# A change to a kernel

A Trainium2 kernel in raw Bass. Each change is traced through the code before it is run; then its result is given, and at the end why.

## The inputs

From the reference program:

~~~python
kernel_name = 'mk_seq_preln_d2_jaxref_r8_6cd992'
~~~

The reference program's inputs, by name, type and shape:

~~~text
L0_attn_hidden_states: float32 [4, 512, 256]
L0_attn_W_DKV_w: float32 [64, 256]
L0_attn_W_DKV_b: float32 [64]
L0_attn_W_UK_w: float32 [2048, 64]
L0_attn_W_UK_b: float32 [2048]
L0_attn_W_UV_w: float32 [2048, 64]
L0_attn_W_UV_b: float32 [2048]
L0_attn_W_KR_w: float32 [64, 128]
L0_attn_W_KR_b: float32 [64]
L0_attn_W_DQ_w: float32 [192, 256]
L0_attn_W_DQ_b: float32 [192]
L0_attn_W_UQ_w: float32 [2048, 192]
L0_attn_W_UQ_b: float32 [2048]
L0_attn_W_QR_w: float32 [64, 128]
L0_attn_W_QR_b: float32 [64]
L0_attn_W_O_w: float32 [256, 2048]
L0_attn_W_O_b: float32 [256]
L0_ffn_router_w: float32 [64, 256]
L0_ffn_gate_up_proj: float32 [64, 128, 256]
L0_ffn_down_proj: float32 [64, 256, 64]
L0_ffn_shared_gate_w: float32 [64, 256]
L0_ffn_shared_up_w: float32 [64, 256]
L0_ffn_shared_down_w: float32 [256, 64]
L0_ffn_shared_expert_gate_w: float32 [1, 256]
L1_attn_W_qkv: float32 [256, 768]
L1_attn_W_o: float32 [256, 256]
L1_ffn_Wg: float32 [256, 8]
L1_ffn_w1: float32 [8, 256, 1024]
L1_ffn_w2: float32 [8, 1024, 256]
~~~

## The kernel

This version passes the check below. Parts that the changes do not touch are left out, as marked.

~~~python
from contextlib import ExitStack
import numpy as np
import concourse.bass as bass
import concourse.mybir as mybir
from concourse.alu_op_type import AluOpType as ALU
F32 = mybir.dt.float32
F32R = mybir.dt.float32r
U32 = mybir.dt.uint32
ACT = mybir.ActivationFunctionType
AX = mybir.AxisListType
P = 128
B, S, D = 4, 512, 256
NT = B * S // P
QT = S // P
DC = D // P
# ... lines 16 to 21 stand in the diff
HG = 4
NG = H1 // HG
SLOT = 32
E1, F1 = 8, 1024
CAP = 640
CT = CAP // P
NEG = -1.0e30
CREDIT = 16
def done(n):
    return n + 1 + CREDIT
def reuse(n, depth):
    return n - depth + 1 + CREDIT
def credit(eng, *sems):
    for s in sems:
        eng.sem_inc(s, CREDIT)
def phase_semaphores(nc, ctx, prefix=""):
# ... lines 38 to 42 left out
    def sem(name):
        taken.append(nc.alloc_semaphore(prefix + name))
        return taken[-1]
    return sem
def identity_matrix(pool, ident, made):
    pool.memset(ident[:, :], 0.0).then_inc(made, 1)
# ... lines 49 to 51 left out
class Norm:
    def __init__(self, nc, ctx, name, x, ident, ps_t, eps):
        sb = lambda n, s: ctx.enter_context(nc.sbuf_tensor(f"{name}_{n}", s, F32))
        sem = phase_semaphores(nc, ctx, name + "_")
        self.x, self.ident, self.ps_t, self.eps = x, ident, ps_t, eps
# ... lines 57 to 68 left out
        self.turned = sem("turned")
        self.xnT_done = sem("xnT_done")
        self.used = sem("used")
        self.copied = sem("copied")
    def vector_stats(self, dve):
# ... lines 74 to 79 left out
        dve.reciprocal(self.rstd[:, :], self.std[:, :]).then_inc(self.rstd_done, 1)
        dve.wait_ge(self.rstd_done, 1)
    def scalar_std(self, act):
        act.wait_ge(self.meanvar_done, NT)
        act.activation(self.std[:, :], self.meanvar[:, :, 1], ACT.Sqrt,
                       bias=self.eps[:, 0:1]).then_inc(self.std_done, 1)
    def vector_tile(self, dve, t, u, copied=False):
        dve.wait_ge(self.turned, reuse(t, 2))
        if copied:
            dve.wait_ge(self.copied, reuse(t, 2))
        dve.tensor_scalar(self.xn[:, u, :], self.x[:, t, :], self.meanvar[:, t, 0:1],
                          self.rstd[:, bass.ts(t, 1)], ALU.subtract, ALU.mult).then_inc(self.xn_done, 1)
    def tensor_turn(self, pe, t, u):
# ... lines 93 to 97 left out
        m.then_inc(self.turned, 1)
    def scalar_tile(self, act, t, u, copied=False):
        act.wait_ge(self.turned, done(t))
        if copied:
            act.wait_ge(self.copied, reuse(t, 2))
# ... lines 103 to 105 left out
def tiles(eng, step):
    with eng.Fori(0, NT // 2) as tt:
        for u in range(2):
            step(2 * tt + u, u)
def ahead(eng, first, second):
    first(0, 0)
    with eng.Fori(0, NT // 2 - 1) as tt:
        for u in range(2):
            first(2 * tt + u + 1, 1 - u)
            second(2 * tt + u, u)
# ... lines 116 to 122 stand in the diff
        w_dkv = sb("w_dkv", [P, DC, KV])
        w_dq = sb("w_dq", [P, DC, QC])
        b_dkv_row = sb("b_dkv_row", [1, KV])
        b_dkv_col = sb("b_dkv_col", [KV, 1])
        b_dq = sb("b_dq", [P, 2])
        w_uq = sb("w_uq", [P, H0, QC + 1])
        w_uk = sb("w_uk", [P, H0, KA])
        w_uv = sb("w_uv", [P, H0, KA])
        w_o = sb("w_o", [P, H0, D])
        b_o = sb("b_o", [1, D])
        ones_row = sb("ones_row", [1, P])
        norm = Norm(nc, ctx, "n1", x, ident, banks[0:2], eps)
        ps_cq, ps_a, ps_c = banks[2:4], banks[4:6], banks[6:8]
        x_loaded, small_loaded, uqk_loaded, uvo_loaded = (
# ... lines 137 to 143 stand in the diff
                xv = ins["hidden"].rearrange("b (t p) d -> p (b t) d", p=P)
                for g in range(4):
                    sp.dma_start(x[:, 4 * g:4 * g + 4, :], xv[:, 4 * g:4 * g + 4, :]).then_inc(x_loaded, 16)
                sp.dma_start(w_uq[:, :, :], ins["w_uq"].rearrange("(h p) k -> p h k", p=P)).then_inc(uqk_loaded, 16)
                sp.dma_start(w_uk[:, :, :], ins["w_uk"].rearrange("(h p) k -> p h k", p=P)).then_inc(uqk_loaded, 16)
            @block.scalar
            def _(act):
                small = [(w_dkv[:, :, :], ins["w_dkv"].rearrange("(c p) k -> p c k", p=P)),
                         (w_dq[:, :, :], ins["w_dq"].rearrange("(c p) k -> p c k", p=P)),
                         (b_dkv_row[:, :], ins["b_dkv"].rearrange("(a k) -> a k", a=1)),
                         (b_dkv_col[:, :], ins["b_dkv"].rearrange("(k a) -> k a", a=1)),
                         (b_dq[:, 0:1], ins["b_dq"][0:P].rearrange("(k a) -> k a", a=1)),
                         (b_dq[0:QC - P, 1:2], ins["b_dq"][P:QC].rearrange("(k a) -> k a", a=1)),
                         (b_o[:, :], ins["b_o"].rearrange("(a k) -> a k", a=1))]
                for to, of in small:
                    act.dma_start(to, of).then_inc(small_loaded, 16)
# ... lines 160 to 169 stand in the diff
                    act.mul(A_all[:, 2 * j:2 * j + 2, 0, :], v[:, :, 0, :], scale).then_inc(a_out, 1)
                    act.mul(A_all[0:KA, 2 * j:2 * j + 2, 1, :], v[0:KA, :, 1, :], scale).then_inc(a_out, 1)
                act.wait_ge(small_loaded, 16 * 7)
                def step(t, u):
                    norm.scalar_tile(act, t, u)
                def latents(t, u):
                    act.wait_ge(norm.used, done(t))
                    m = ps_cq[u]
                    act.activation(cqT[:, 0, bass.ts(t, P)], m[:, 0:P], ACT.Identity, bias=b_dq[:, 0:1])
                    act.activation(cqT[0:QC - P, 1, bass.ts(t, P)], m[0:QC - P, P:2 * P], ACT.Identity,
                                   bias=b_dq[0:QC - P, 1:2]).then_inc(cq_out, 1)
# ... lines 181 to 187 stand in the diff
                identity_matrix(pool, ident, made)
# ... lines 189 to 195 stand in the diff
                for j in range(H0 // 2):
                    dve.wait_ge(n_mm, j + 1)
                    dve.tensor_copy(N_all[:, j, :], ps_a[j % 2][:, 0:D]).then_inc(n_out, 1)
                dve.wait_ge(n_mm, H0 // 2 + 1)
                dve.tensor_copy(bias_out[:, :], ps_a[0][0:1, 0:D]).then_inc(n_out, 1)
# ... lines 201 to 209 stand in the diff
                credit(pe, norm.turned, norm.used)
                pe.wait_ge(uqk_loaded, 32)
                for j in range(H0 // 2):
                    if j >= 2:
                        pe.wait_ge(a_out, 2 * (j - 1))
                    v = ps_a[j % 2][:, 0:4 * KA].rearrange("p (h c k) -> p h c k", h=2, c=2)
# ... lines 216 to 222 left out
                pe.wait_ge(a_out, H0)
                for j in range(H0 // 2):
                    if j >= 2:
                        pe.wait_ge(n_out, j - 1)
                    for i in range(2):
                        h = 2 * j + i
                        m = pe.matmul(ps_a[j % 2][i * KV:(i + 1) * KV, 0:D], w_uv[:, h, 0:KV], w_o[:, h, :],
                                      start=True, stop=True)
# ... lines 231 to 237 stand in the diff
                pe.wait_ge(made, 2)
                def latents(t, u):
                    pe.wait_ge(norm.xnT_done, done(t))
                    pe.wait_ge(c_out, reuse(t, 2))
                    pe.wait_ge(cq_out, reuse(t, 2))
                    m, mq = ps_c[u], ps_cq[u]
                    xs = norm.xnT
                    for c in range(DC):
                        pe.matmul(m[:, 0:KV], xs[:, u, c, :], w_dkv[:, c, :], start=(c == 0), stop=False)
                    pe.matmul(m[:, 0:KV], ones_row[:, :], b_dkv_row[:, :], start=False, stop=True)
                    for to, w in ((m[0:KV, KV:KV + P], w_dkv[:, :, :]), (mq[:, 0:P], w_dq[:, :, 0:P]),
                                  (mq[0:QC - P, P:2 * P], w_dq[:, :, P:QC])):
                        for c in range(DC):
# ... lines 251 to 283 stand in the diff
                sp.wait_ge(zero_set, 1)
                for e in range(E1):
                    sp.dma_start(dispatched[e * CAP:(e + 1) * CAP, :].rearrange("(p r) d -> p (r d)", p=P),
                                 zeros[:, :]).then_inc(cleared, 16)
# ... lines 288 to 422 stand in the diff
        sem = phase_semaphores(nc, ctx, name + "_")
        W = chunks * P
        rows = sb("rows", [P, 2, W])
        turned_rows = sb("turned_rows", [P, 2, W])
        ones_row = sb("ones_row", [1, P])
        half = min(W, 512)
        wide = W > 512
        ps_t = [[psum[:, (2 * u + i) * 512:(2 * u + i) * 512 + half] for i in range(1 + wide)] for u in range(2)]
        ps_o = [psum[:, (4 + u) * 512:(4 + u) * 512 + D] for u in range(2)]
        ones_set, staged, turned = sem("ones_set"), sem("staged"), sem("turned")
        copied, copied_right, projected, added = sem("copied"), sem("copied_right"), sem("projected"), sem("added")
        with nc.Block() as block:
            @block.gpsimd
            def _(pool):
                credit(pool, staged)
                pool.memset(ones_row[:, :], 1.0).then_inc(ones_set, 1)
                def stage(t, u):
                    pool.wait_ge(turned, reuse(t, 2))
                    pool.tensor_copy(rows[:, u, :], mixes[:, t, :]).then_inc(staged, 1)
                tiles(pool, stage)
            @block.tensor
            def _(pe):
                credit(pe, turned, projected)
                pe.wait_ge(ones_set, 1)
                def turn(t, u):
                    pe.wait_ge(staged, done(t))
                    pe.wait_ge(copied, reuse(t, 2))
# ... lines 450 to 454 left out
                    m.then_inc(turned, 1)
                def project(t, u):
                    pe.wait_ge(copied, done(t))
                    if wide:
                        pe.wait_ge(copied_right, done(t))
                    pe.wait_ge(added, reuse(t, 2))
# ... lines 461 to 465 left out
                    m.then_inc(projected, 1)
                ahead(pe, turn, project)
            @block.scalar
            def _(act):
                credit(act, copied)
                def copy(t, u):
                    act.wait_ge(turned, done(t))
                    act.wait_ge(projected, reuse(t, 2))
                    act.copy(turned_rows[:, u, 0:half], ps_t[u][0]).then_inc(copied, 1)
                tiles(act, copy)
            @block.vector
            def _(dve):
                credit(dve, copied_right, added)
                def copy(t, u):
                    if wide:
                        dve.wait_ge(turned, done(t))
                        dve.wait_ge(projected, reuse(t, 2))
                        dve.tensor_copy(turned_rows[:, u, half:W], ps_t[u][1]).then_inc(copied_right, 1)
                def add(t, u):
                    dve.wait_ge(projected, done(t))
                    dve.tensor_tensor(x[:, t, :], ps_o[u], x[:, t, :], ALU.add).then_inc(added, 1)
                ahead(dve, copy, add)
def experts_prepare(nc, x, ident, eps, banks, xT_hi, xT_lo, comb_dram, ins):
    with ExitStack() as ctx:
        sb = lambda n, s: ctx.enter_context(nc.sbuf_tensor(n, s, F32))
        sem = phase_semaphores(nc, ctx, "experts_prepare_")
# ... lines 492 to 503 left out
        w_loaded, hi_done = sem("w_loaded"), sem("hi_done")
# ... lines 505 to 507 left out
        with nc.Block() as block:
            @block.sync
            def _(sp):
                sp.dma_start(w_r[:, :, :], ins["w_router"].rearrange("(c p) k -> p c k", p=P)).then_inc(w_loaded, 16)
                sp.wait_ge(combT_done, NT // 4)
                sp.dma_start(comb_dram[:, :], combT[:, :]).then_inc(stored, 16)
                sp.wait_ge(stored, 16)
            @block.gpsimd
            def _(pool):
                credit(pool, norm.copied)
                def copy(t, u):
                    pool.wait_ge(norm.xnT_done, done(t))
                    pool.tensor_copy(xT_hi[:, :, bass.ts(t, P)], norm.xnT[:, u, :, :]).then_inc(hi_done, 1)
                    pool.wait_ge(hi_done, t + 1)
                    pool.tensor_tensor(xT_lo[:, :, bass.ts(t, P)], norm.xnT[:, u, :, :],
                                       xT_hi[:, :, bass.ts(t, P)].bitcast(F32), ALU.subtract).then_inc(norm.copied, 1)
# ... lines 524 to 583 left out
def experts(nc, x, psum, xT_hi, xT_lo, comb_dram, ins):
    with ExitStack() as ctx:
        sb = lambda n, s, d=F32: ctx.enter_context(nc.sbuf_tensor(n, s, d))
        sem = phase_semaphores(nc, ctx, "experts_")
        PR = 4
        TURNS = E0 // 2 // PR
        UNITS = PR * B
        GU = 2 * DC * P
# ... lines 592 to 601 left out
        ps_u = [psum[:, (2 + u) * 512:(3 + u) * 512] for u in range(2)]
        ps_o = [psum[:, (4 + 2 * u) * 512:(6 + 2 * u) * 512] for u in range(2)]
# ... lines 604 to 608 left out
        hi_done, lo_done = sem("hi_done"), sem("lo_done")
        down_done, added = sem("down_done"), sem("added")
        def unit(g, k):
            return B + g * UNITS + k
        def split(g, p):
            return 1 + g * PR + p
# ... lines 615 to 714 left out
                def high(n, u, v):
                    act.wait_ge(hidden_done, done(n))
                    act.wait_ge(down_done, reuse(n, 4))
                    act.copy(hidden_hi[:, v, :], hidden[:, u, :]).then_inc(hi_done, 1)
# ... lines 719 to 752 left out
                def low(n, p):
                    pool.wait_ge(w_hi_done, done(n))
                    pool.tensor_tensor(w_lo[:, p, :], w_raw[:, p, :], w_hi[:, p, :].bitcast(F32),
                                       ALU.subtract).then_inc(w_split, 1)
# ... lines 757 to 761 left out
                def turn(g, last):
                    split_at = splits_in_turn(g, last, lambda g, p, used: low(split(g, p), p))
                    for k in range(UNITS):
                        scale(unit(g, k), k % 2, k % 4, 2 * (g * (UNITS // 4) + k // 4 + 2))
                        split_at(k)
# ... lines 767 to 776 left out
                def low(n, u, v):
                    dve.wait_ge(hi_done, done(n))
                    dve.tensor_tensor(hidden_lo[:, v, :], hidden[:, u, :], hidden_hi[:, v, :].bitcast(F32),
                                      ALU.subtract).then_inc(lo_done, 1)
                def add(n, b):
                    dve.wait_ge(down_done, done(n))
                    xb = x[:, b * QT:(b + 1) * QT, :].rearrange("p t d -> p (t d)")
                    dve.tensor_tensor(xb, ps_o[b % 2], xb, ALU.add).then_inc(added, 1)
# ... lines 785 to 807 left out
        sb = lambda n, s, d=F32: ctx.enter_context(nc.sbuf_tensor(n, s, d))
        sem = phase_semaphores(nc, ctx, "alibi_prepare_")
# ... lines 810 to 817 left out
            def _(sp):
                sp.dma_start(w_v[:, :, :], ins["w_v"].rearrange("(c p) k -> p c k", p=P)).then_inc(w_loaded, 16)
                sp.dma_start(w_out[:, :, :], ins["w_out1"].rearrange("(c p) k -> p c k", p=P)).then_inc(w_out_loaded, 16)
                sp.wait_ge(w_out_loaded, 16)
# ... lines 822 to 830 left out
                def copy(t, u):
                    pool.wait_ge(norm.xnT_done, done(t))
                    pool.tensor_copy(xT[:, :, bass.ts(t, P)], norm.xnT[:, u, :, :]).then_inc(norm.copied, 1)
                tiles(pool, copy)
            @block.scalar
            def _(act):
                credit(act, norm.xnT_done)
                norm.scalar_std(act)
                tiles(act, lambda t, u: norm.scalar_tile(act, t, u, copied=True))
# ... lines 840 to 863 left out
def alibi_attention(nc, ident, banks, xT, v_all, biases, Y_all, ins):
    with ExitStack() as ctx:
        sb = lambda n, s, d=F32: ctx.enter_context(nc.sbuf_tensor(n, s, d))
        sem = phase_semaphores(nc, ctx, "alibi_")
        GU = QT * HG
        UNITS = NG * GU
# ... lines 870 to 877 left out
        neg_max = sb("neg_max1", [P, UNITS])
        probs = sb("probs1", [P, 2, S])
        probsT = sb("probsT1", [P, 2, S])
        yT = sb("yT", [P, S])
        recip = sb("recip1", [P, GU, 1])
        carrier = sb("carrier", [1, UNITS])
        ps_s, ps_t, ps_yT, ps_q, ps_k = banks[0:3], banks[3:5], banks[5], banks[6], banks[7]
        mix = ps_q.rearrange("p (n k) -> p n k", n=GU)
        w_loaded, padded, v_staged = sem("w_loaded"), sem("padded"), sem("v_staged")
        q_made, k_made, q_hi_out, k_masked_out = sem("q_made"), sem("k_made"), sem("q_hi_out"), sem("k_masked_out")
        q_out, k_out = sem("q_out"), sem("k_out")
        scored, maxed, exped, turned = sem("scored"), sem("maxed"), sem("exped"), sem("turned")
        copied = [sem("copied_even"), sem("copied_odd")]
        mixed, yT_out, turned_back, recips, normed = (
            sem(n) for n in ("mixed", "yT_out", "turned_back", "recips", "normed"))
        scale = 1.0 / float(np.sqrt(HD1))
        def unit(b, k):
            return b * UNITS + k
        def pair(b, k):
            return b * (UNITS // 2) + k // 2
        def group(b, g):
            return b * NG + g
        def head(k):
            return k // GU * HG + k % HG
# ... lines 902 to 907 left out
            def _(sp):
                sp.dma_start(w_qk[:, :, :, :, :], ins["w_qk"].rearrange("g a (c p) m -> p g a c m", p=P)).then_inc(w_loaded, 16)
                sp.dma_start(lo_rows[:, :], ins["lo_rows"]).then_inc(w_loaded, 16)
# ... lines 911 to 924 left out
                def queries(b, g):
                    pe.wait_ge(normed, reuse(group(b, g), 2) if g else reuse(group(b, g), 1))
                    for c in range(DC):
                        m = pe.matmul(ps_q, w_qk[:, g, 0, c, :], xT[:, c, bass.ts(b, S)],
                                      start=(c == 0), stop=(c == DC - 1))
                    m.then_inc(q_made, 1)
# ... lines 931 to 1008 left out
                def copy(b, k):
                    n = unit(b, k)
                    act.wait_ge(turned, done(n))
                    act.wait_ge(mixed, reuse(n, 2))
                    act.copy(probsT[:, k % 2, 0:keys(k)], ps_t[k % 2][:, 0:keys(k)]).then_inc(copied[1], 1)
# ... lines 1014 to 1055 left out
                def copy(b, k):
                    n = unit(b, k)
                    dve.wait_ge(turned, done(n))
                    dve.wait_ge(mixed, reuse(n, 2))
                    dve.tensor_copy(probsT[:, k % 2, 0:keys(k)], ps_t[k % 2][:, 0:keys(k)]).then_inc(copied[0], 1)
# ... lines 1061 to 1089 left out
        sb = lambda n, s, d=F32: ctx.enter_context(nc.sbuf_tensor(n, s, d))
        sem = phase_semaphores(nc, ctx, "capacity_route_")
# ... lines 1092 to 1102 left out
        both = sb("both", [P, NT, E1])
        earlier = sb("earlier", [P, P])
        ones = sb("ones", [P, P])
        before = sb("before", [P, NT, E1])
# ... lines 1107 to 1115 left out
        topped, step, counted, exped, sent = sem("topped"), sem("step"), sem("counted"), sem("exped"), sem("sent")
        with nc.Block() as block:
            @block.sync
            def _(sp):
                sp.dma_start(w_g[:, :, :], ins["w_g"].rearrange("(c p) k -> p c k", p=P)).then_inc(w_loaded, 16)
# ... lines 1121 to 1129 left out
                def copy(t, u):
                    pool.wait_ge(norm.xn_done, done(t))
                    pool.tensor_copy(xn_all[:, t, :], norm.xn[:, u, :]).then_inc(norm.copied, 1)
# ... lines 1133 to 1142 left out
            def _(act):
                credit(act, norm.xnT_done)
                norm.scalar_std(act)
                tiles(act, lambda t, u: norm.scalar_tile(act, t, u))
                act.wait_ge(step, 1)
                act.activation(shifted[:, :, :], shifted[:, :, :], ACT.Exp).then_inc(exped, 1)
# ... lines 1149 to 1234 left out
def capacity_experts(nc, ident, banks, dispatched, returned, ins):
    with ExitStack() as ctx:
        sb = lambda n, s: ctx.enter_context(nc.sbuf_tensor(n, s, F32))
        sem = phase_semaphores(nc, ctx, "capacity_")
# ... lines 1239 to 1246 left out
        ps_t, ps_h, ps_o = banks[0:2], banks[2:6], banks[6:8]
# ... lines 1248 to 1251 left out
        turned, rowsT_done, up_done = sem("turned"), sem("rowsT_done"), sem("up_done")
# ... lines 1253 to 1257 left out
        with nc.Block() as block:
# ... lines 1259 to 1282 left out
            def _(pe):
# ... lines 1284 to 1317 left out
                def turn(e, ee, u):
                    turn_rows(e, ee, u)
                    up(e, ee, u)
                    down(e, ee, u)
                turns(pe, turn)
            @block.scalar
            def _(act):
                credit(act, relu_left)
                def turn(e, ee, u):
# ... lines 1327 to 1333 left out
            def _(dve):
                credit(dve, rowsT_done, relu_right, out_done)
                def turn(e, ee, u):
# ... lines 1337 to 1356 left out
def combine(nc, x, returned, slots, gates, out):
    with ExitStack() as ctx:
        sem = phase_semaphores(nc, ctx, "combine_")
        first = ctx.enter_context(nc.sbuf_tensor("first", [P, NT, D], F32))
# ... lines 1361 to 1363 left out
        half, summed, stored = sem("half"), sem("summed"), sem("stored")
        with nc.Block() as block:
# ... lines 1366 to 1376 left out
            def _(dve):
                for t in range(NT):
                    dve.wait_ge(fetched[0][t % RING], 16 * (t // RING + 1))
                    dve.scalar_tensor_tensor(out=x[:, t, :], in0=first[:, t, :], scalar=gates[:, 0, t:t + 1],
                                             in1=x[:, t, :], op0=ALU.mult, op1=ALU.add).then_inc(half, 1)
                    dve.wait_ge(half, t + 1)
                    dve.wait_ge(fetched[1][t % RING], 16 * (t // RING + 1))
                    dve.scalar_tensor_tensor(out=x[:, t, :], in0=second[:, t, :], scalar=gates[:, 1, t:t + 1],
                                             in1=x[:, t, :], op0=ALU.mult, op1=ALU.add).then_inc(summed, 1)
            @block.sync
            def _(sp):
                outv = out.rearrange("b (t p) d -> p (b t) d", p=P)
                for g in range(NT // 2):
                    sp.wait_ge(summed, 2 * g + 2)
                    sp.dma_start(outv[:, 2 * g:2 * g + 2, :], x[:, 2 * g:2 * g + 2, :]).then_inc(stored, 16)
                sp.wait_ge(stored, 16 * (NT // 2))
def two_layers(nc, ins, out):
    with ExitStack() as ctx:
        sb = lambda n, s, d=F32: ctx.enter_context(nc.sbuf_tensor(n, s, d))
        x = sb("x", [P, NT, D])
        ident = sb("ident", [P, P])
        eps = sb("eps", [P, 1])
        psum = ctx.enter_context(nc.psum_tensor("psum", [P, 8 * 512], F32))
        banks = [psum[:, k * 512:(k + 1) * 512] for k in range(8)]
        comb_dram = nc.dram_tensor("comb_dram", [E0 + 2, NT * P], F32, kind="Internal").ap()
# ... lines 1402 to 1419 stand in the diff
            experts(nc, x, psum, xT_hi, xT_lo, comb_dram, ins)
        with ExitStack() as alibi:
            sl = lambda n, s: alibi.enter_context(nc.sbuf_tensor(n, s, F32))
            xT = sl("xT1", [P, DC, B * S])
            v_all = sl("v_all", [P, NT, D])
            biases = sl("biases", [P, H1, S])
# ... lines 1426 to 1435 left out
def layout(**w):
    a = {n: np.asarray(v) for n, v in w.items()}
    at, f0 = "L0_attn_", "L0_ffn_"
# ... lines 1439 to 1459 left out
def kernel(**inputs):
# ... lines 1461 to 1464 left out
    ins = {n: nc.dram_tensor("in_" + n, a.shape, mybir.dt.from_np(a.dtype), kind="ExternalInput").ap()
# ... lines 1466 to 1470 left out
~~~

## The check

Each version is built for the chip and then run in the instruction-level simulator with its race detector on. The run must end, and the outputs must be finite and agree with the reference within bounds. A version can fail by a data race, a semaphore race, a deadlock, NaN or inf, wrong values, a read of memory that it has not written, or a refusal by the build. The simulator fills memory that was never written with NaN and refuses most reads of bytes that still belong to an earlier tile.

## Change 1, to the kernel above

~~~diff
--- before.py
+++ after.py
@@ -16,6 +16,7 @@
 EPS = 1e-5
 H0, HD0, KV, QC = 16, 128, 64, 192
 KA = KV + 1
+SPLIT = 97
 E0, I0 = 64, 64
 TOP0 = 8
 H1, HD1 = 16, 16
@@ -116,7 +117,7 @@
     first(NT - 1, 1)
     second(NT - 2, 0)
     second(NT - 1, 1)
-def latent_prepare(nc, x, ident, eps, banks, c_aug, cT, cqT, A_all, N_all, bias_out, ins):
+def latent_prepare(nc, x, ident, eps, banks, c_rows, c_first, c_second, cqT, A_all, N_all, bias_out, ins):
     with ExitStack() as ctx:
         sb = lambda n, s: ctx.enter_context(nc.sbuf_tensor(n, s, F32))
         sem = phase_semaphores(nc, ctx, "latent_prepare_")
@@ -137,7 +138,7 @@
             sem(n) for n in ("x_loaded", "small_loaded", "uqk_loaded", "uvo_loaded"))
         made, consts = sem("made"), sem("consts")
         a_mm, a_out, n_mm, n_out = (sem(n) for n in ("a_mm", "a_out", "n_mm", "n_out"))
-        c_out, cq_out = sem("c_out"), sem("cq_out")
+        zeroed, c_hi_done, c_out, cq_out = sem("zeroed"), sem("c_hi_done"), sem("c_out"), sem("cq_out")
         with nc.Block() as block:
             @block.sync
             def _(sp):
@@ -160,10 +161,10 @@
                 act.dma_start(w_uv[:, :, :], ins["w_uv"].rearrange("(h p) k -> p h k", p=P)).then_inc(uvo_loaded, 16)
                 act.dma_start(w_o[:, :, :], ins["w_o"].rearrange("(h p) k -> p h k", p=P)).then_inc(uvo_loaded, 16)
                 credit(act, norm.xnT_done, cq_out)
-                act.wait_ge(consts, 3)
+                act.wait_ge(consts, 2)
                 norm.scalar_std(act)
                 scale = float(1.0 / np.sqrt(np.float32(HD0)))
-                act.wait_ge(consts, 4)
+                act.wait_ge(consts, 3)
                 for j in range(H0 // 2):
                     act.wait_ge(a_mm, j + 1)
                     v = ps_a[j % 2][:, 0:4 * KA].rearrange("p (h c k) -> p h c k", h=2, c=2)
@@ -181,7 +182,6 @@
                 ahead(act, step, latents)
             @block.gpsimd
             def _(pool):
-                pool.memset(c_aug[:, :, KV:KA], 1.0).then_inc(consts, 1)
                 pool.memset(ones_row[:, :], 1.0).then_inc(consts, 1)
                 pool.memset(eps[:, :], EPS).then_inc(consts, 1)
                 pool.memset(A_all[:, :, :, :], 0.0).then_inc(consts, 1)
@@ -189,7 +189,10 @@
             @block.vector
             def _(dve):
                 credit(dve, norm.xn_done, c_out)
-                dve.memset(cT[KV:KA, :], 1.0)
+                dve.memset(c_first[KV:SPLIT, :].bitcast(F32), 0.0).then_inc(zeroed, 1)
+                dve.wait_ge(zeroed, 1)
+                dve.memset(c_first[KV:KA, :].bitcast(F32), 1.0)
+                dve.memset(c_first[SPLIT - 1:SPLIT, :].bitcast(F32), 1.0)
                 dve.memset(cqT[QC - P:QC - P + 1, 1, :], 1.0)
                 dve.wait_ge(x_loaded, 64)
                 norm.vector_stats(dve)
@@ -201,9 +204,14 @@
                 def latents(t, u):
                     dve.wait_ge(norm.used, done(t))
                     m = ps_c[u]
-                    dve.tensor_copy(c_aug[:, t, 0:KV], m[:, 0:KV])
-                    dve.tensor_scalar(cT[0:KV, bass.ts(t, P)], m[0:KV, KV:KV + P], b_dkv_col[:, 0:1],
-                                      None, ALU.add).then_inc(c_out, 1)
+                    dve.tensor_scalar(c_first[0:KV, bass.ts(t, P)], m[0:KV, KV:KV + P], b_dkv_col[:, 0:1],
+                                      None, ALU.add).then_inc(c_hi_done, 1)
+                    dve.tensor_copy(c_rows[:, t, :], m[:, 0:KV])
+                    dve.wait_ge(c_hi_done, t + 1)
+                    dve.tensor_copy(c_second[0:KV, bass.ts(t, P)], c_first[0:KV, bass.ts(t, P)].bitcast(F32))
+                    dve.scalar_tensor_tensor(c_second[KV:2 * KV, bass.ts(t, P)], m[0:KV, KV:KV + P],
+                                             b_dkv_col[:, 0:1], c_first[0:KV, bass.ts(t, P)].bitcast(F32),
+                                             ALU.add, ALU.subtract).then_inc(c_out, 1)
                 ahead(dve, lambda t, u: norm.vector_tile(dve, t, u), latents)
             @block.tensor
             def _(pe):
@@ -231,7 +239,7 @@
                     m.then_inc(n_mm, 1)
                 pe.wait_ge(n_out, H0 // 2)
                 pe.wait_ge(small_loaded, 16 * 7)
-                pe.wait_ge(consts, 4)
+                pe.wait_ge(consts, 1)
                 for h in range(H0):
                     pe.matmul(ps_a[0][0:1, 0:D], w_uv[:, h, KV:KA], w_o[:, h, :], start=(h == 0), stop=False)
                 pe.matmul(ps_a[0][0:1, 0:D], ones_row[:, 0:1], b_o[:, :], start=False, stop=True).then_inc(n_mm, 1)
@@ -251,33 +259,41 @@
                             mm = pe.matmul(to, w[:, c, :], xs[:, u, c, :], start=(c == 0), stop=(c == DC - 1))
                     mm.then_inc(norm.used, 1)
                 ahead(pe, lambda t, u: norm.tensor_turn(pe, t, u), latents)
-def latent_attention(nc, ident, banks, c_aug, cT, cqT, A_all, U_all, dispatched):
+def latent_attention(nc, ident, banks, c_rows, c_first, c_second, cqT, A_all, UT_all, dispatched):
     with ExitStack() as ctx:
-        sb = lambda n, s: ctx.enter_context(nc.sbuf_tensor(n, s, F32))
+        sb = lambda n, s, d=F32: ctx.enter_context(nc.sbuf_tensor(n, s, d))
         sem = phase_semaphores(nc, ctx, "latent_")
+        HU = 2 * P
         A_now = sb("A_now", [P, 2, KA])
-        q_now = sb("q_now", [KA, S])
-        neg_max = sb("neg_max", [P, QT])
+        q_raw = sb("q_raw", [KA, S])
+        q_first = sb("q_first", [SPLIT, 2, S], F32R)
+        q_second = sb("q_second", [P, 2, S], F32R)
+        c_hi = sb("c_hi", [P, QT, P], F32R)
+        c_lo = sb("c_lo", [P, QT, KV], F32R)
+        neg_max = sb("neg_max", [P, 2 * QT])
         probs = sb("probs", [P, 2, S])
-        probsT = sb("probsT", [P, 2, S])
-        recip = sb("recip", [P, QT, 1])
-        ps_s, ps_t, ps_u, ps_q = banks[0:4], banks[4:6], banks[6], banks[7]
-        mix = ps_u[:, 0:QT * KA].rearrange("p (q k) -> p q k", q=QT)
-        A_staged, q_made, q_out = sem("A_staged"), sem("q_made"), sem("q_out")
+        probsT_hi = sb("probsT_hi", [P, 2, QT, HU], F32R)
+        probsT_lo = sb("probsT_lo", [P, 2, QT, HU], F32R)
+        recip = sb("recip", [KV, S])
+        c_now = sb("c_now", [P, QT, KV])
+        zeros = sb("zeros", [P, CT * D])
+        ps_s, ps_t, ps_u, ps_q = banks[0:2], banks[2:4], banks[4:6], banks[6:8]
+        A_staged, q_made, q_out, q_split = sem("A_staged"), sem("q_made"), sem("q_out"), sem("q_split")
+        bias_split = sem("bias_split")
+        filled, c_now_done, c_hi_done, c_staged = sem("filled"), sem("c_now_done"), sem("c_hi_done"), sem("c_staged")
         scored, maxed, exped, turned = sem("scored"), sem("maxed"), sem("exped"), sem("turned")
-        copied = [sem("copied_even"), sem("copied_odd")]
+        hi_done, lo_done = sem("hi_done"), sem("lo_done")
         mixed, normed, recips = sem("mixed"), sem("normed"), sem("recips")
-        zeros = sb("zeros", [P, CT * D])
         zero_set, cleared = sem("zero_set"), sem("cleared")
-        def heads(eng, b, head):
-            head(b, 0, True, False)
-            with eng.Fori(1, H0 - 1) as h:
-                head(b, h, False, False)
-            head(b, H0 - 1, False, True)
+        def pairs(eng, b, pair):
+            pair(b, 0, True, False)
+            with eng.Fori(1, H0 // 2 - 1) as j:
+                pair(b, 2 * j, False, False)
+            pair(b, H0 - 2, False, True)
         def unit(b, h, q):
             return (b * H0 + h) * QT + q
-        def pair(b, h, q):
-            return (b * H0 + h) * (QT // 2) + q // 2
+        def half(b, h, i):
+            return (b * H0 + h) * 2 + i
         with nc.Block() as block:
             @block.sync
             def _(sp):
@@ -288,135 +304,223 @@
                 sp.wait_ge(cleared, 16 * E1)
             @block.gpsimd
             def _(pool):
-                credit(pool, A_staged)
+                credit(pool, A_staged, q_split, c_now_done, c_staged)
+                def stage(m, h):
+                    pool.wait_ge(q_made, reuse(m, 1))
+                    pool.tensor_copy(A_now[:, :, :], A_all[:, bass.ds(h, 1), :, :]
+                                     .rearrange("p a c k -> p (a c) k")).then_inc(A_staged, 1)
+                def split(m, u):
+                    pool.wait_ge(q_out, done(m))
+                    pool.tensor_tensor(q_second[0:KV, u, :], q_raw[0:KV, :], q_first[0:KV, u, :].bitcast(F32),
+                                       ALU.subtract).then_inc(q_split, 1)
+                def stage_c(b):
+                    pool.wait_ge(mixed, reuse(half(b, 0, 0), 1))
+                    pool.tensor_copy(c_now[:, :, :], c_rows[:, bass.ts(b, QT), :]).then_inc(c_now_done, 1)
+                    pool.wait_ge(c_hi_done, done(b))
+                    pool.tensor_tensor(c_lo[:, :, :], c_now[:, :, :], c_hi[:, :, 0:KV].bitcast(F32),
+                                       ALU.subtract).then_inc(c_staged, 1)
+                pool.wait_ge(filled, 1)
+                stage(0, 0)
                 pool.memset(zeros[:, :], 0.0).then_inc(zero_set, 1)
                 with pool.Fori(0, B) as b:
-                    with pool.Fori(0, H0) as h:
-                        m = b * H0 + h
-                        pool.wait_ge(q_made, reuse(m, 1))
-                        pool.tensor_copy(A_now[:, :, :], A_all[:, h, :, :]).then_inc(A_staged, 1)
+                    stage_c(b)
+                    with pool.Fori(0, H0 // 2) as j:
+                        for u in range(2):
+                            h = 2 * j + u
+                            stage(b * H0 + h + 1, (h + 1) % H0)
+                            split(b * H0 + h, u)
             @block.tensor
             def _(pe):
                 credit(pe, q_made, scored, turned, mixed)
-                def queries(b, h):
+                def queries(b, h, u):
                     m = b * H0 + h
                     pe.wait_ge(A_staged, done(m))
-                    pe.wait_ge(q_out, reuse(m, 1))
-                    pe.matmul(ps_q[0:KA, :], A_now[:, 0, :], cqT[:, 0, bass.ts(b, S)], start=True, stop=False)
-                    pe.matmul(ps_q[0:KA, :], A_now[0:KA, 1, :], cqT[0:KA, 1, bass.ts(b, S)],
+                    pe.wait_ge(q_out, reuse(m, 2))
+                    pe.matmul(ps_q[u][0:KA, :], A_now[:, 0, :], cqT[:, 0, bass.ts(b, S)], start=True, stop=False)
+                    pe.matmul(ps_q[u][0:KA, :], A_now[0:KA, 1, :], cqT[0:KA, 1, bass.ts(b, S)],
                               start=False, stop=True).then_inc(q_made, 1)
-                def scores(b, h, q):
+                def scores(b, h, u, q):
                     if q == 0:
-                        pe.wait_ge(q_out, done(b * H0 + h))
-                    pe.wait_ge(exped, reuse(unit(b, h, q), 4))
-                    pe.matmul(ps_s[q][:, :], q_now[:, bass.ts(q, P)], cT[:, bass.ts(b, S)],
-                              start=True, stop=True).then_inc(scored, 1)
+                        pe.wait_ge(q_split, done(b * H0 + h))
+                        pe.wait_ge(bias_split, done(b * H0 + h))
+                    pe.wait_ge(exped, reuse(unit(b, h, q), 2))
+                    pe.matmul(ps_s[q % 2], q_first[:, u, q * P:(q + 1) * P], c_first[:, bass.ts(b, S)],
+                              start=True, stop=False)
+                    pe.matmul(ps_s[q % 2], q_second[:, u, q * P:(q + 1) * P], c_second[:, bass.ts(b, S)],
+                              start=False, stop=True).then_inc(scored, 1)
                 def turn(b, h, q):
-                    pe.wait_ge(exped, done(unit(b, h, q)))
-                    pe.wait_ge(copied[q % 2], reuse(pair(b, h, q), 1))
+                    n = unit(b, h, q)
+                    pe.wait_ge(exped, done(n))
+                    pe.wait_ge(lo_done, reuse(n, 2))
                     for k in range(QT):
-                        m = pe.transpose(ps_t[q % 2][:, bass.ts(k, P)], probs[:, q % 2, bass.ts(k, P)],
+                        m = pe.transpose(ps_t[q % 2][:, k * P:(k + 1) * P], probs[:, q % 2, k * P:(k + 1) * P],
                                          ident[:, :])
                     m.then_inc(turned, 1)
-                def mixes(b, h, q):
-                    if q == 0:
-                        pe.wait_ge(normed, reuse(b * H0 + h, 1))
-                    pe.wait_ge(copied[q % 2], done(pair(b, h, q)))
+                def mixes(b, h, u, i):
+                    if i == 0:
+                        pe.wait_ge(normed, reuse(b * H0 + h, 2))
+                    pe.wait_ge(lo_done, done(unit(b, h, 2 * i + 1)))
+                    to = ps_u[u][:, i * HU:(i + 1) * HU]
                     for k in range(QT):
-                        m = pe.matmul(mix[:, q, :], probsT[:, q % 2, bass.ts(k, P)], c_aug[:, b * QT + k, :],
-                                      start=(k == 0), stop=(k == QT - 1))
+                        pe.matmul(to, c_hi[:, k, :], probsT_hi[:, i, k, :], start=(k == 0), stop=False)
+                        pe.matmul(to[0:KV, :], c_lo[:, k, :], probsT_hi[:, i, k, :], start=False, stop=False)
+                        m = pe.matmul(to, c_hi[:, k, :], probsT_lo[:, i, k, :], start=False, stop=(k == QT - 1))
                     m.then_inc(mixed, 1)
-                def head(b, h, first, last):
-                    scores(b, h, 2)
-                    if not last:
-                        queries(b, h + 1)
-                    turn(b, h, 0)
-                    if not first:
-                        mixes(b, h - 1, 3)
-                    scores(b, h, 3)
-                    turn(b, h, 1)
-                    mixes(b, h, 0)
-                    turn(b, h, 2)
-                    mixes(b, h, 1)
-                    if not last:
-                        scores(b, h + 1, 0)
-                    turn(b, h, 3)
-                    mixes(b, h, 2)
-                    if not last:
-                        scores(b, h + 1, 1)
+                def pair(b, h0, first, last):
+                    for u in range(2):
+                        h = h0 + u
+                        for q in range(QT):
+                            turn(b, h, q)
+                            if q < 2:
+                                scores(b, h, u, q + 2)
+                            elif u == 0 or not last:
+                                scores(b, h + 1, 1 - u, q - 2)
+                            if q == 0 and (u == 1 or not first):
+                                mixes(b, h - 1, 1 - u, 1)
+                            if q == 2:
+                                mixes(b, h, u, 0)
+                                if not last:
+                                    queries(b, h + 2, u)
                 with pe.Fori(0, B) as b:
-                    queries(b, 0)
-                    scores(b, 0, 0)
-                    scores(b, 0, 1)
-                    heads(pe, b, head)
-                    mixes(b, H0 - 1, 3)
+                    queries(b, 0, 0)
+                    queries(b, 1, 1)
+                    scores(b, 0, 0, 0)
+                    scores(b, 0, 0, 1)
+                    pe.wait_ge(c_staged, done(b))
+                    pairs(pe, b, pair)
+                    mixes(b, H0 - 1, 1, 1)
             @block.scalar
             def _(act):
-                credit(act, q_out, exped, copied[1])
-                def queries(b, h):
+                credit(act, q_out, exped, hi_done, c_hi_done)
+                def queries(b, h, u):
                     m = b * H0 + h
                     act.wait_ge(q_made, done(m))
-                    act.wait_ge(scored, done(m * QT - 1))
-                    act.copy(q_now[:, :], ps_q[0:KA, :]).then_inc(q_out, 1)
-                def exps(b, h, q):
+                    act.wait_ge(q_split, reuse(m, 1))
+                    act.wait_ge(bias_split, reuse(m, 1))
+                    act.copy(q_raw[:, :], ps_q[u][0:KA, :])
+                    act.copy(q_second[KV:2 * KV, u, :], ps_q[u][0:KV, :])
+                    act.copy(q_first[0:KA, u, :], ps_q[u][0:KA, :]).then_inc(q_out, 1)
+                def exps(b, h, u, q):
                     n = unit(b, h, q)
                     act.wait_ge(maxed, done(n))
                     act.wait_ge(turned, reuse(n, 2))
-                    act.activation(probs[:, q % 2, :], ps_s[q][:, :], ACT.Exp,
-                                   bias=neg_max[:, q:q + 1]).then_inc(exped, 1)
-                def copy(b, h, q):
+                    act.activation(probs[:, q % 2, :], ps_s[q % 2], ACT.Exp,
+                                   bias=neg_max[:, u * QT + q:u * QT + q + 1]).then_inc(exped, 1)
+                def high(b, h, q):
                     n = unit(b, h, q)
+                    i = q // 2
                     act.wait_ge(turned, done(n))
-                    act.wait_ge(mixed, reuse(n, 2))
-                    act.copy(probsT[:, q % 2, :], ps_t[q % 2][:, :]).then_inc(copied[1], 1)
-                def head(b, h, first, last):
-                    exps(b, h, 1)
-                    exps(b, h, 2)
-                    copy(b, h, 1)
-                    if not last:
-                        queries(b, h + 1)
-                    exps(b, h, 3)
-                    if not last:
-                        exps(b, h + 1, 0)
-                    copy(b, h, 3)
+                    if q % 2 == 0:
+                        act.wait_ge(mixed, reuse(half(b, h, i), 2))
+                    act.copy(probsT_hi[:, i, :, (q % 2) * P:(q % 2 + 1) * P],
+                             ps_t[q % 2].rearrange("p (k n) -> p k n", k=QT)).then_inc(hi_done, 1)
+                def pair(b, h0, first, last):
+                    for u in range(2):
+                        h = h0 + u
+                        for q in range(QT):
+                            if q < QT - 1:
+                                exps(b, h, u, q + 1)
+                            elif u == 0 or not last:
+                                exps(b, h + 1, 1 - u, 0)
+                            high(b, h, q)
+                            if q == 2 and not last:
+                                queries(b, h + 2, u)
+                act.wait_ge(filled, 1)
                 with act.Fori(0, B) as b:
-                    queries(b, 0)
-                    exps(b, 0, 0)
-                    heads(act, b, head)
+                    act.wait_ge(c_now_done, done(b))
+                    act.copy(c_hi[:, :, 0:KV], c_now[:, :, :]).then_inc(c_hi_done, 1)
+                    queries(b, 0, 0)
+                    queries(b, 1, 1)
+                    exps(b, 0, 0, 0)
+                    pairs(act, b, pair)
             @block.vector
             def _(dve):
-                credit(dve, maxed, copied[0], normed)
-                def maxes(b, h, q):
+                credit(dve, bias_split, maxed, lo_done, normed)
+                dve.memset(c_hi[:, :, KV:P].bitcast(F32), 1.0)
+                dve.memset(q_first[KV:SPLIT, :, :].bitcast(F32), 0.0).then_inc(filled, 1)
+                def split_bias(b, h, u):
+                    m = b * H0 + h
+                    dve.wait_ge(q_out, done(m))
+                    dve.tensor_tensor(q_first[SPLIT - 1:SPLIT, u, :], q_raw[KV:KA, :],
+                                      q_first[KV:KA, u, :].bitcast(F32), ALU.subtract).then_inc(bias_split, 1)
+                def maxes(b, h, u, q):
                     dve.wait_ge(scored, done(unit(b, h, q)))
-                    dve.tensor_reduce(neg_max[:, q:q + 1], ps_s[q][:, :], AX.X, ALU.max,
+                    dve.tensor_reduce(neg_max[:, u * QT + q:u * QT + q + 1], ps_s[q % 2], AX.X, ALU.max,
                                       negate=True).then_inc(maxed, 1)
-                def copy(b, h, q):
+                def low(b, h, q):
                     n = unit(b, h, q)
-                    dve.wait_ge(turned, done(n))
-                    dve.wait_ge(mixed, reuse(n, 2))
-                    dve.tensor_copy(probsT[:, q % 2, :], ps_t[q % 2][:, :]).then_inc(copied[0], 1)
-                def norms(b, h):
+                    i = q // 2
+                    dve.wait_ge(hi_done, done(n))
+                    if q % 2 == 0:
+                        dve.wait_ge(mixed, reuse(half(b, h, i), 2))
+                    at = slice((q % 2) * P, (q % 2 + 1) * P)
+                    dve.tensor_tensor(probsT_lo[:, i, :, at], ps_t[q % 2].rearrange("p (k n) -> p k n", k=QT),
+                                      probsT_hi[:, i, :, at].bitcast(F32), ALU.subtract).then_inc(lo_done, 1)
+                def norms(b, h, u):
                     m = b * H0 + h
-                    dve.wait_ge(mixed, done(m * QT + QT - 1))
-                    dve.reciprocal(recip[:, :, :], mix[:, :, KV:KA]).then_inc(recips, 1)
+                    dve.wait_ge(mixed, done(half(b, h, 1)))
+                    dve.reciprocal(recip[:, :], ps_u[u][KV:2 * KV, :]).then_inc(recips, 1)
                     dve.wait_ge(recips, m + 1)
-                    dve.tensor_tensor(U_all[:, bass.ts(b, QT), h, :], mix[:, :, 0:KV],
-                                      recip[:, :, :].to_broadcast([P, QT, KV]), ALU.mult).then_inc(normed, 1)
-                def head(b, h, first, last):
-                    maxes(b, h, 2)
-                    copy(b, h, 0)
-                    if not first:
-                        norms(b, h - 1)
-                    maxes(b, h, 3)
-                    copy(b, h, 2)
-                    if not last:
-                        maxes(b, h + 1, 0)
-                        maxes(b, h + 1, 1)
+                    dve.tensor_tensor(UT_all[u * KV:(u + 1) * KV, bass.ts(b * (H0 // 2) + (h - u) // 2, S)],
+                                      ps_u[u][0:KV, :], recip[:, :], ALU.mult).then_inc(normed, 1)
+                def pair(b, h0, first, last):
+                    for u in range(2):
+                        h = h0 + u
+                        for q in range(QT):
+                            if q < 2:
+                                maxes(b, h, u, q + 2)
+                            elif u == 0 or not last:
+                                maxes(b, h + 1, 1 - u, q - 2)
+                            low(b, h, q)
+                            if q == 2 and (u == 1 or not first):
+                                norms(b, h - 1, 1 - u)
+                            if q == 3 and not last:
+                                split_bias(b, h + 2, u)
                 with dve.Fori(0, B) as b:
-                    maxes(b, 0, 0)
-                    maxes(b, 0, 1)
-                    heads(dve, b, head)
-                    norms(b, H0 - 1)
+                    split_bias(b, 0, 0)
+                    split_bias(b, 1, 1)
+                    maxes(b, 0, 0, 0)
+                    maxes(b, 0, 0, 1)
+                    pairs(dve, b, pair)
+                    norms(b, H0 - 1, 1)
+def latent_out(nc, x, psum, UT_all, w, bias_row):
+    with ExitStack() as ctx:
+        sb = lambda n, s: ctx.enter_context(nc.sbuf_tensor(f"out0_{n}", s, F32))
+        sem = phase_semaphores(nc, ctx, "out0_")
+        HP = H0 // 2
+        mixes = sb("mixes", [P, 2, HP, P])
+        ones_row = sb("ones_row", [1, P])
+        ps_o = [psum[:, u * 512:u * 512 + D] for u in range(2)]
+        ones_set, staged, projected, added = sem("ones_set"), sem("staged"), sem("projected"), sem("added")
+        with nc.Block() as block:
+            @block.gpsimd
+            def _(pool):
+                credit(pool, staged)
+                pool.memset(ones_row[:, :], 1.0).then_inc(ones_set, 1)
+                with pool.Fori(0, B) as b:
+                    for q in range(QT):
+                        u = q % 2
+                        pool.wait_ge(projected, reuse(b * QT + q, 2))
+                        v = UT_all[:, bass.ts(b, HP * S)].rearrange("p (k n) -> p k n", k=HP)
+                        pool.tensor_copy(mixes[:, u, :, :], v[:, :, q * P:(q + 1) * P]).then_inc(staged, 1)
+            @block.tensor
+            def _(pe):
+                credit(pe, projected)
+                pe.wait_ge(ones_set, 1)
+                def project(t, u):
+                    pe.wait_ge(staged, done(t))
+                    pe.wait_ge(added, reuse(t, 2))
+                    for k in range(HP):
+                        pe.matmul(ps_o[u], mixes[:, u, k, :], w[:, k, :], start=(k == 0), stop=False)
+                    pe.matmul(ps_o[u], ones_row[:, :], bias_row[:, :], start=False, stop=True).then_inc(projected, 1)
+                tiles(pe, project)
+            @block.vector
+            def _(dve):
+                credit(dve, added)
+                def add(t, u):
+                    dve.wait_ge(projected, done(t))
+                    dve.tensor_tensor(x[:, t, :], ps_o[u], x[:, t, :], ALU.add).then_inc(added, 1)
+                tiles(dve, add)
 def project_out(nc, name, x, ident, psum, mixes, chunks, w, bias_row=None):
     with ExitStack() as ctx:
         sb = lambda n, s: ctx.enter_context(nc.sbuf_tensor(f"{name}_{n}", s, F32))
@@ -1402,18 +1506,18 @@
         dispatched = nc.dram_tensor("dispatched_dram", [E1 * CAP, D], F32, kind="Internal").ap()
         returned = nc.dram_tensor("returned_dram", [E1 * CAP, D], F32, kind="Internal").ap()
         with ExitStack() as latent:
-            sl = lambda n, s: latent.enter_context(nc.sbuf_tensor(n, s, F32))
-            U_all = sl("U_all", [P, NT, H0, KV])
+            sl = lambda n, s, d=F32: latent.enter_context(nc.sbuf_tensor(n, s, d))
+            UT_all = sl("UT_all", [P, B * (H0 // 2) * S])
             N_all = sl("N_all", [P, H0 // 2, D])
             bias_out = sl("bias_out", [1, D])
-            c_aug = sl("c_aug", [P, NT, KA])
-            cT = sl("cT", [KA, B * S])
+            c_rows = sl("c_rows", [P, NT, KV])
+            c_first = sl("c_first", [SPLIT, B * S], F32R)
+            c_second = sl("c_second", [P, B * S], F32R)
             cqT = sl("cqT", [P, 2, B * S])
             A_all = sl("A_all", [P, H0, 2, KA])
-            latent_prepare(nc, x, ident, eps, banks, c_aug, cT, cqT, A_all, N_all, bias_out, ins)
-            latent_attention(nc, ident, banks, c_aug, cT, cqT, A_all, U_all, dispatched)
-            project_out(nc, "out0", x, ident, psum, U_all[:, :, :, :].rearrange("p t h k -> p t (h k)"),
-                        H0 * KV // P, N_all, bias_out)
+            latent_prepare(nc, x, ident, eps, banks, c_rows, c_first, c_second, cqT, A_all, N_all, bias_out, ins)
+            latent_attention(nc, ident, banks, c_rows, c_first, c_second, cqT, A_all, UT_all, dispatched)
+            latent_out(nc, x, psum, UT_all, N_all, bias_out)
         with ExitStack() as mixture:
             xT_hi, xT_lo = (mixture.enter_context(nc.sbuf_tensor(n, [P, DC, B * S], F32R)) for n in ("xT_hi", "xT_lo"))
             experts_prepare(nc, x, ident, eps, banks, xT_hi, xT_lo, comb_dram, ins)
~~~

### Trace

1. The diff, hunk by hunk.
- `SPLIT = 97`; new arguments `c_rows`, `c_first`, `c_second`; semaphores `zeroed`, `c_hi_done`.
- The `c_aug` memset goes; ScalarE's `consts` waits drop to 2 and 3, TensorE's to 1.
- VectorE memsets `c_first` rows 64..96; `latents` writes `c_first`, `c_rows`, `c_second` from `ps_c[u]`.
- `latent_attention`: F32R tiles `q_first`, `q_second`, `c_hi`, `c_lo`, `probsT_hi`, `probsT_lo`; banks `ps_s` 0-1, `ps_t` 2-3, `ps_u` 4-5, `ps_q` 6-7; all four engine programs rewritten in head pairs.
- New `latent_out`; `UT_all` replaces `U_all`.

2. `consts`. GpSimd increments in the order `ones_row`, `eps`, `A_all`: wait 2 precedes the use of `eps`, wait 3 the `A_all` writes, wait 1 the `ones_row` read. The three thresholds match the shortened list.

3. Prepare, VectorE. `zeroed` separates the zero fill of rows 64..96 from the two ones rows. `c_hi_done` has no credit and `wait_ge(c_hi_done, t + 1)` guards the read-back of `c_first`. `c_out` sits on the last PSUM reader. `m[0:KV, KV:KV + P]` is the only PSUM tensor input; `b_dkv_col` and `c_first` both start at partition 0. Outputs start at 0, 64 and 96.

4. Arithmetic. Scores: `q_first` rows 0..63 hi(q) times hi(c), row 64 hi(bias) times 1, rows 65..95 zero times zero, row 96 lo(bias) times 1; `q_second` rows 0..63 lo(q) times hi(c), rows 64..127 hi(q) times lo(c). Only lo times lo is dropped. Mixes: `c_hi` columns 64..127 are ones, so `ps_u[u]` rows 64..127 hold the softmax sum per query, which `recip` inverts. `UT_all` rows `u*KV` match `N_all` rows `i * KV` for head `2j + i`; column block `b*8 + j` matches `v[:, k, ...]` in `latent_out`.

5. PSUM bits in `mixes`. Half 0 (columns 0..255) ends before half 1 issues `start=True` in the same bank. The Trainium skill, "PSUM — Partial Sum Buffer", states that this clears bits and leaves data, so half 0 survives; matmuls also complete in program order. The `to[0:KV, :]` write adds where the 128-row first matmul set the bits.

6. Does the schedule start? With `done(n) = n + 17`, `reuse(n, d) = n - d + 17`: GpSimd waits `filled`, runs `stage(0, 0)` (`q_made >= 16`, credit), `stage_c(0)` (`mixed >= 16`), needs `c_hi_done >= 17` from ScalarE's first copy, then `stage(1, 1)` needs queries 0, `split(0)` needs `q_out >= 17`. ScalarE `queries(0, 1, 1)` needs `q_split`, `bias_split >= 17`, from split 0 and `split_bias(b, 0, 0)`. TensorE `queries(0, 1, 1)` needs `A_staged >= 18`. Each is supplied.

7. Middle head h. TensorE `queries(h + 2)` after `mixes(h, u, 0)` needs stage h+2, which GpSimd issues after split h, long done. ScalarE `queries(h + 2)` needs split h+1, which follows stage h+2 and needs only queries h+1. `high(h, 2)` needs `mixed >= reuse(2h + 1, 2)`, i.e. `mixes(h - 1, ., 1)`, issued at q = 0 of head h. `mixes(h, u, 0)` needs norms h-2, run at q = 2 of head h-1. At the batch end `stage(16, 0)` needs queries 15; `split(16)` comes after `stage_c(1)`, which needs `mixed >= 48`, all 32 halves, none depending on GpSimd beyond split 15. No cycle appears. The last `stage(64, 0)` only rewrites `A_now` after queries 63.

8. Slot reuse of `q_first[:, u]`, `q_second[:, u]`. The wait `act.wait_ge(scored, ...)` is gone. ScalarE waits `q_made >= done(h + 2)`, and those matmuls follow `scores(b, h, u, 3)` (q = 1) on TensorE, completing in program order. At a batch start every earlier score precedes `queries(b, 0, 0)`. GpSimd's and VectorE's writes hang on `q_out`. `q_raw` is rewritten only after `q_split` and `bias_split` of m-1.

9. Is `q_raw` complete when `q_out` fires? The increment is on the third copy alone. The skill's PSUM page gives ScalarE a strict FIFO queue; the first two copies write other bytes than the third and precede it on that queue, the usual single-increment form. This is ordering by queue, not by its own semaphore, and remains a small exposure.

10. Banks. `ps_s[q % 2]`: rewrite waits exp n-2, which waited max n-2; readers are serial. `ps_t`: ScalarE `high`, then VectorE `low` via `hi_done`, then `turn` n+2 via `lo_done`. `probs`: `exps` waits turn n-2. `probsT_hi[:, i]`: even q waits the previous mix of that half; odd q follows on the same engine; the previous `low` reader precedes that mix through `lo_done`. `ps_u[u]`: `normed` depth 2. `ps_q[u]`: `q_out` depth 2. `neg_max` column rewritten 8 units later, ordered through `scored` and `exped`.

11. `recip` reuse. The old `mixes` waited `normed` at depth 1, which ordered the next reciprocal behind the last multiply. Now reciprocal m+1 waits `mixed` half 1 of head m+1. That mix needs `lo_done` of unit (m+1, 3), a VectorE instruction issued after `norms(m)` at q = 2, so the chain runs multiply, later `low`, mix, reciprocal. At the batch end `norms(14)` sits at q = 2 of head 15, before `low(15, 3)`. Closed.

12. `c_now`, `c_hi`, `c_lo`. `stage_c(b)` waits all mixes of b-1, which follow `c_staged` of b-1; ScalarE's `c_hi` write follows `c_now_done`. The ones in `c_hi` precede `filled`, which ScalarE waits. `recips` counts m+1 in head order.

13. Operand legality of `split_bias`. Inputs `q_raw[KV:KA]` and `q_first[KV:KA, u]` both start at partition 64, satisfying the rule in "VectorE: DVE Perf Modes" on two SBUF inputs; the output is one row at 96. Partition-shifted outputs (`q_second[KV:2*KV]`, `recip`, `UT_all[64:128]`) start on quadrants. Whether memsets through `.bitcast(F32)` may feed an F32R matmul, and whether a 64-column F32R stationary is accepted, the Trainium skill does not say; this stays open.

14. Space per partition in attention, KiB. Held: `x` 16, `ident` 0.5, `UT_all` 64, `N_all` 8, `bias_out` 1, `c_rows` 4, `c_first` 8, `c_second` 8, `cqT` 16, `A_all` 8.1: 133.6. Local: 0.5 + 2 + 4 + 4 + 2 + 1 + 4 + 8 + 8 + 2 + 1 + 5 = 41.5; total 175. In prepare: weights about 39.5 (`w_uq` 12.1, `w_o` 16, `w_uk` and `w_uv` 8.1, rest 3.5) plus norm tiles, growth about 8 over the passing version; near 180 against about 208.

15. `latent_out`. Stage t waits project t-2, project waits stage t and add t-2, add waits project t; `t = b*QT + q` has parity `q % 2`, matching `tiles`. Bank access is serial.

16. Weighing. No printed line leaves a race, cycle or unwritten read. The riskiest new access is ScalarE's overwrite of `q_first[0:KA, u, :]` without the old `scored` wait, closed by `act.wait_ge(q_made, done(m))`. The open exposure is a build refusal over the F32R operands. A pass is expected.

Verdict before the run: it passes the check (chance of passing: 62 in 100).

### Result

The version passed the check.

## Why change 1 passed

A near version failed with a data race:

~~~text
RaceCondition: Serialization hazard (Pool instruction with Q7 core 4 reading SBUF partitions 64-79 then Pool instruction with Q7 core 0 reading SBUF partitions 64-79): the earlier instruction is Pool instruction #17 and engine Pool is only synchronized with Pool instructions through #13 when the current instruction issues; two Q7 cores both reading, or both writing, the same 16 SBUF partitions at the same time can corrupt data and hang the Pool engine (seen on trn2 hardware). Make the Pool engine wait for the earlier instruction's completion before it issues the current one.
Earlier instruction:
[cut]
~~~

From that version to this one (the hunks that bear on the fault; 4 others are left out):

~~~diff
--- before.py
+++ after.py
@@ -312,15 +313,11 @@
                     pool.wait_ge(q_out, done(m))
                     pool.tensor_tensor(q_second[0:KV, u, :], q_raw[0:KV, :], q_first[0:KV, u, :].bitcast(F32),
-                                       ALU.subtract)
-                    pool.tensor_tensor(q_first[SPLIT - 1:SPLIT, u, :], q_raw[KV:KA, :],
-                                       q_first[KV:KA, u, :].bitcast(F32), ALU.subtract)
-                    pool.tensor_copy(q_second[KV:2 * KV, u, :], q_first[0:KV, u, :].bitcast(F32)).then_inc(q_split, 1)
+                                       ALU.subtract).then_inc(q_split, 1)
                 def stage_c(b):
                     pool.wait_ge(mixed, reuse(half(b, 0, 0), 1))
-                    pool.tensor_copy(c_hi[:, :, 0:KV], c_rows[:, bass.ts(b, QT), :]).then_inc(c_hi_done, 1)
+                    pool.tensor_copy(c_now[:, :, :], c_rows[:, bass.ts(b, QT), :]).then_inc(c_now_done, 1)
                     pool.wait_ge(c_hi_done, done(b))
-                    pool.memset(carrier[:, :], 0.0)
-                    pool.tensor_tensor(c_lo[:, :, :], c_rows[:, bass.ts(b, QT), :],
-                                       c_hi[:, :, 0:KV].bitcast(F32), ALU.subtract).then_inc(c_staged, 1)
+                    pool.tensor_tensor(c_lo[:, :, :], c_now[:, :, :], c_hi[:, :, 0:KV].bitcast(F32),
+                                       ALU.subtract).then_inc(c_staged, 1)
                 pool.wait_ge(filled, 1)
                 stage(0, 0)
@@ -346,4 +343,5 @@
                     if q == 0:
                         pe.wait_ge(q_split, done(b * H0 + h))
+                        pe.wait_ge(bias_split, done(b * H0 + h))
                     pe.wait_ge(exped, reuse(unit(b, h, q), 2))
                     pe.matmul(ps_s[q % 2], q_first[:, u, q * P:(q + 1) * P], c_first[:, bass.ts(b, S)],
@@ -396,10 +392,12 @@
             @block.scalar
             def _(act):
-                credit(act, q_out, exped, hi_done)
+                credit(act, q_out, exped, hi_done, c_hi_done)
                 def queries(b, h, u):
                     m = b * H0 + h
                     act.wait_ge(q_made, done(m))
                     act.wait_ge(q_split, reuse(m, 1))
+                    act.wait_ge(bias_split, reuse(m, 1))
                     act.copy(q_raw[:, :], ps_q[u][0:KA, :])
+                    act.copy(q_second[KV:2 * KV, u, :], ps_q[u][0:KV, :])
                     act.copy(q_first[0:KA, u, :], ps_q[u][0:KA, :]).then_inc(q_out, 1)
                 def exps(b, h, u, q):
@@ -436,7 +436,12 @@
             @block.vector
             def _(dve):
-                credit(dve, maxed, lo_done, normed)
+                credit(dve, bias_split, maxed, lo_done, normed)
                 dve.memset(c_hi[:, :, KV:P].bitcast(F32), 1.0)
                 dve.memset(q_first[KV:SPLIT, :, :].bitcast(F32), 0.0).then_inc(filled, 1)
+                def split_bias(b, h, u):
+                    m = b * H0 + h
+                    dve.wait_ge(q_out, done(m))
+                    dve.tensor_tensor(q_first[SPLIT - 1:SPLIT, u, :], q_raw[KV:KA, :],
+                                      q_first[KV:KA, u, :].bitcast(F32), ALU.subtract).then_inc(bias_split, 1)
                 def maxes(b, h, u, q):
                     dve.wait_ge(scored, done(unit(b, h, q)))
@@ -470,5 +475,9 @@
                             if q == 2 and (u == 1 or not first):
                                 norms(b, h - 1, 1 - u)
+                            if q == 3 and not last:
+                                split_bias(b, h + 2, u)
                 with dve.Fori(0, B) as b:
+                    split_bias(b, 0, 0)
+                    split_bias(b, 1, 1)
                     maxes(b, 0, 0, 0)
                     maxes(b, 0, 0, 1)
~~~

The exposed place is GpSimd's `split`. The deciding rule is the message's: two Q7 cores must not both read, or both write, the same 16 partitions without a wait. The Trainium skill, "GPSIMD Engine Reference", adds that consecutive Pool instructions are no barrier between cores.

Cores count from the operand's start partition. The near version ran `pool.tensor_tensor(q_first[SPLIT - 1:SPLIT, u, :], q_raw[KV:KA, :], ...)`. Its inputs start at 64, so core 0 reads within 64-79, as the message says. The earlier instruction #17, with core 4 on 64-79, is cut. It is likely the 128-partition `A_all` copy of `stage`, or the `c_lo` subtract. The wait `pool.wait_ge(q_out, done(m))` implies only the stage of head m, while the stage of head m + 1 is issued just before `split`.

In the passing version every Pool operand of `latent_attention` starts at partition 0, so each core keeps its own 16 partitions. `split` holds only the subtract on `[0:KV]`. The row-64 subtract moved to VectorE's `split_bias`, which TensorE and ScalarE wait on through `bias_split`. The shifted write became `act.copy(q_second[KV:2 * KV, u, :], ps_q[u][0:KV, :])`. This version on a chip: not run.

The trace in hindsight. The forecast was right, but no step tested the Pool cores against start partitions, the risk the near version shows. Step 16 named a different access. Steps 6 to 8, 10 and 11 decided it, and their thresholds recount (17, 18, 48). Step 14 has one false figure: "rest 3.5" is 3,852 bytes, 3.8 KiB, so the weights total 39.9, not 39.5. Its "near 180" rests on left-out norm tiles. The run settles step 13's doubt for the build: the bitcast memsets and the 64-column F32R stationary were accepted. It settles step 9's single `q_out` increment for the simulator only.

To carry over. When a change adds GpSimd compute instructions, check the start partition of each operand. One that does not start at 0 puts a different Q7 core on those partitions, so where it and an earlier Pool instruction both read, or both write, the same 16 partitions with different cores, it needs a wait or an explicit drain between the two, or another engine.
